# Attention + MoE kernel: start-up loads, norm/gate schedule, slot zeroing, routing step and a PSUM bank assignment rearranged

A Trainium2 kernel in raw Bass, reviewed for correctness before it was run.

## The reference

~~~python
import numpy as np
import jax
import jax.numpy as jnp
def _softmax(x, axis=-1):
    return jax.nn.softmax(x, axis=axis)
def _gelu(x):
    return jax.nn.gelu(x, approximate=True)
def _silu(x):
    return jax.nn.silu(x)
def _sigmoid(x):
    return jax.nn.sigmoid(x)
def _layernorm(x, axis=-1, eps=1e-05):
    m = jnp.mean(x, axis=axis, keepdims=True)
    v = jnp.var(x, axis=axis, keepdims=True)
    return (x - m) / jnp.sqrt(v + eps)
def _scatter_add(tgt, idx, src, axis=0):
    return tgt.at[idx].add(src)
def _segment_sum(src, seg, n):
    return jax.ops.segment_sum(src, seg, n)
kernel_name = 'mk_prb_d1_jaxref_r8_fd708a'
def setup_inputs(seed: int=0):
    np.random.seed(seed)
    _w = jnp.asarray
    def _L0_attn_setup():
        import jax, jax.numpy as jnp
        import numpy as np
        N_HEADS = 16
        LOCAL_WINDOW = 64
        ROPE_BASE = 10000.0
        def _rotate_half(x):
            x1 = x[..., 0::2]
            x2 = x[..., 1::2]
            return jnp.stack((-x2, x1), axis=-1).reshape(x.shape)
        def _rope_cache(T, hd, dtype):
            half = hd // 2
            inv_freq = 1.0 / ROPE_BASE ** (jnp.arange(half, dtype=dtype) / half)
            t = jnp.arange(T, dtype=dtype)
            freqs = t[:, None] * inv_freq[None, :]
            cos = jnp.repeat(jnp.cos(freqs), 2, axis=-1)
            sin = jnp.repeat(jnp.sin(freqs), 2, axis=-1)
            return (cos, sin)
        key = jax.random.key(seed)
        k1, k2, k3, k4 = jax.random.split(key, 4)
        B, T, C = (2, 256, 128)
        x = jax.random.normal(k1, (B, T, C), dtype=jnp.float32)
        Wqkv = jax.random.normal(k2, (3 * C, C), dtype=jnp.float32) * 0.02
        Wproj = jax.random.normal(k3, (C, C), dtype=jnp.float32) * 0.02
        bproj = jax.random.normal(k4, (C,), dtype=jnp.float32) * 0.02
        return {'x': x, 'Wqkv': Wqkv, 'Wproj': Wproj, 'bproj': bproj}
    _L0_attn_in = _L0_attn_setup()
    def _L0_ffn_setup():
        import jax, jax.numpy as jnp
        import numpy as np
        NUM_EXPERTS = 8
        TOP_K = 2
        D = 128
        H = 4 * D
        B, S = (4, 256)
        key = jax.random.key(seed)
        ks = jax.random.split(key, 8)
        s = 0.02
        return {'x': jax.random.normal(ks[0], (B, S, D), dtype=jnp.float32), 'gate_w': jax.random.normal(ks[1], (NUM_EXPERTS, D), dtype=jnp.float32) * s, 'gate_b': jnp.zeros((NUM_EXPERTS,), dtype=jnp.float32), 'w1': jax.random.normal(ks[2], (NUM_EXPERTS, D, H), dtype=jnp.float32) * s, 'b1': jnp.zeros((NUM_EXPERTS, H), dtype=jnp.float32), 'w2': jax.random.normal(ks[3], (NUM_EXPERTS, H, D), dtype=jnp.float32) * s, 'b2': jnp.zeros((NUM_EXPERTS, D), dtype=jnp.float32)}
    _L0_ffn_in = _L0_ffn_setup()
    _d = {'L0_attn_x': _L0_attn_in['x'], 'L0_attn_Wqkv': _L0_attn_in['Wqkv'], 'L0_attn_Wproj': _L0_attn_in['Wproj'], 'L0_attn_bproj': _L0_attn_in['bproj'], 'L0_ffn_gate_w': _L0_ffn_in['gate_w'], 'L0_ffn_gate_b': _L0_ffn_in['gate_b'], 'L0_ffn_w1': _L0_ffn_in['w1'], 'L0_ffn_b1': _L0_ffn_in['b1'], 'L0_ffn_w2': _L0_ffn_in['w2'], 'L0_ffn_b2': _L0_ffn_in['b2']}
    _x0 = _d['L0_attn_x']
    _d['L0_attn_x'] = jax.random.normal(jax.random.fold_in(jax.random.key(seed), 1), (32, 256, 128), dtype=_x0.dtype)
    del _x0
    return _d
def reference(L0_attn_x, L0_attn_Wqkv, L0_attn_Wproj, L0_attn_bproj, L0_ffn_gate_w, L0_ffn_gate_b, L0_ffn_w1, L0_ffn_b1, L0_ffn_w2, L0_ffn_b2):
    def _L0_attn_ref(x, Wqkv, Wproj, bproj):
        import jax, jax.numpy as jnp
        import numpy as np
        N_HEADS = 16
        LOCAL_WINDOW = 64
        ROPE_BASE = 10000.0
        def _rotate_half(x):
            x1 = x[..., 0::2]
            x2 = x[..., 1::2]
            return jnp.stack((-x2, x1), axis=-1).reshape(x.shape)
        def _rope_cache(T, hd, dtype):
            half = hd // 2
            inv_freq = 1.0 / ROPE_BASE ** (jnp.arange(half, dtype=dtype) / half)
            t = jnp.arange(T, dtype=dtype)
            freqs = t[:, None] * inv_freq[None, :]
            cos = jnp.repeat(jnp.cos(freqs), 2, axis=-1)
            sin = jnp.repeat(jnp.sin(freqs), 2, axis=-1)
            return (cos, sin)
        B, T, C = x.shape
        H = N_HEADS
        hd = C // H
        qkv = (x @ Wqkv.T).reshape(B, T, 3, H, hd).transpose(2, 0, 3, 1, 4)
        q, k, v = (qkv[0], qkv[1], qkv[2])
        cos, sin = _rope_cache(T, hd, x.dtype)
        cos = cos[None, None]
        sin = sin[None, None]
        q = q * cos + _rotate_half(q) * sin
        k = k * cos + _rotate_half(k) * sin
        scale = 1.0 / jnp.sqrt(jnp.asarray(hd, dtype=x.dtype))
        scores = jnp.einsum('bhqd,bhkd->bhqk', q, k) * scale
        i = jnp.arange(T)[:, None]
        j = jnp.arange(T)[None, :]
        allow = (j <= i) & (jnp.abs(i - j) <= LOCAL_WINDOW)
        scores = jnp.where(allow[None, None], scores, jnp.asarray(-jnp.inf, dtype=x.dtype))
        attn = jax.nn.softmax(scores, axis=-1)
        y = jnp.einsum('bhqk,bhkd->bhqd', attn, v)
        y = y.transpose(0, 2, 1, 3).reshape(B, T, C)
        return y @ Wproj.T + bproj
    def _L0_ffn_ref(x, gate_w, gate_b, w1, b1, w2, b2):
        import jax, jax.numpy as jnp
        import numpy as np
        NUM_EXPERTS = 8
        TOP_K = 2
        D = 128
        H = 4 * D
        B, S = (4, 256)
        orig_shape = x.shape
        xf = x.reshape(-1, orig_shape[-1])
        gates = xf @ gate_w.T + gate_b
        weights, indices = jax.lax.top_k(gates, TOP_K)
        weights = jax.nn.softmax(weights, axis=-1)
        out = jnp.zeros_like(xf)
        for e in range(NUM_EXPERTS):
            w_e = jnp.sum(weights * (indices == e), axis=-1, keepdims=True)
            h = jax.nn.gelu(xf @ w1[e] + b1[e], approximate=False)
            out = out + w_e * (h @ w2[e] + b2[e])
        return out.reshape(orig_shape)
    x = L0_attn_x
    xn = _layernorm(x, axis=-1)
    x = x + _L0_attn_ref(xn, L0_attn_Wqkv, L0_attn_Wproj, L0_attn_bproj) + _L0_ffn_ref(xn, L0_ffn_gate_w, L0_ffn_gate_b, L0_ffn_w1, L0_ffn_b1, L0_ffn_w2, L0_ffn_b2)
    return x
_drawn_inputs = setup_inputs
def setup_inputs(seed=0):
    import zlib
    import numpy as np
    out = dict(_drawn_inputs(seed))
    spreads = {'L0_ffn_gate_b': (0.0, 0.1), 'L0_ffn_b1': (0.0, 0.48), 'L0_ffn_b2': (0.0, 0.1)}
    factors = {'L0_attn_Wqkv': 6.39, 'L0_attn_Wproj': 6.27, 'L0_attn_bproj': 2.773}
    for name, (base, spread) in spreads.items():
        noise = np.random.default_rng([zlib.crc32(name.encode()), seed]).standard_normal(out[name].shape)
        drawn = base * np.exp(spread * noise) if base else spread * noise
        out[name] = jnp.asarray(drawn.astype(out[name].dtype))
    for name, factor in factors.items():
        out[name] = (out[name] * factor).astype(out[name].dtype)
    return out
~~~

## The kernel before

This version passed the check below.

~~~python
import concourse.bass as bass
from concourse import mybir
from contextlib import ExitStack
ENGINES = ("tensor", "vector", "scalar", "gpsimd", "sync")
class Queues:
    def __init__(self, sems):
        self.sems = sems
        self.count = {name: 0 for name in sems}
        self.lists = {e: [] for e in ENGINES}
        self.waited = {e: {} for e in ENGINES}
    def wait(self, eng, *marks):
        for mark in marks:
            if mark is None:
                continue
            name, value = mark
            if self.waited[eng].get(name, 0) < value:
                self.waited[eng][name] = value
                self.lists[eng].append(("wait", name, value))
    def put(self, eng, fn, *marks, inc=True):
        self.wait(eng, *marks)
        if not inc:
            self.lists[eng].append(("run", fn, None, 0))
            return None
        self.count[eng] += 1
        self.lists[eng].append(("run", fn, eng, 1))
        return (eng, self.count[eng])
    def dma(self, eng, sem, fn, *marks):
        self.wait(eng, *marks)
        self.count[sem] += 16
        self.lists[eng].append(("run", fn, sem, 16))
        return (sem, self.count[sem])
    def emit(self, name, eng):
        for what, *rest in self.lists[name]:
            if what == "wait":
                eng.wait_ge(self.sems[rest[0]], rest[1])
            else:
                fn, sem, n = rest
                ins = fn(eng)
                if sem is not None:
                    ins.then_inc(self.sems[sem], n)
def attention_moe_kernel(nc, x, wqkv, wproj, bproj, gate_w, gate_b, w1, b1, w2, b2, cf, cb, out):
    f32 = mybir.dt.float32
    bf16 = mybir.dt.bfloat16
    i32 = mybir.dt.int32
    ALU = mybir.AluOpType
    ACT = mybir.ActivationFunctionType
    AX = mybir.AxisListType
    P = 128
    NT = 64
    NB = 32
    NE = 8
    SL = 256
    NS = 64 + 7
    F = 512
    NEG = -3.0e38
    EPS = 1e-5
    SCALE = 8.0 ** -0.5
    CUT = 28
    NW = 4
    NV = 6
    GRP = 8
    Dst = [nc.dram_tensor(f"stack_{i}", (2, 6, P, 256), bf16).ap() for i in range(3)]
    Md = nc.dram_tensor("maxima", (2, 48, P), bf16).ap()
    Xs = nc.dram_tensor("slots_x", (NS * SL, P), f32).ap()
    Ys = nc.dram_tensor("slots_y", (NS * SL, P), f32).ap()
    ctx = ExitStack()
    with ctx:
        def sb(name, shape, dt=f32):
            return ctx.enter_context(nc.sbuf_tensor(name, shape, dt))
        xr = sb("xr", [P, NT, P])
        xn = sb("xn", [P, NT, P])
        xnT = sb("xnT", [P, NT * P])
        wq_s = sb("wq_s", [P, 384])
        wp_s = sb("wp_s", [P, P])
        gw_s = sb("gw_s", [P, NE])
        bp_s = sb("bp_s", [P, P])
        gb_s = sb("gb_s", [P, NE])
        cf_s = sb("cf_s", [P, 128 + 1024 + 8 + NS])
        cb_s = sb("cb_s", [P, 7 * 128], bf16)
        identf = cf_s[:, 0:128]
        cosT = cf_s[:, 128:640].rearrange("p (t c) -> p t c", t=2)
        sinT = cf_s[:, 640:1152].rearrange("p (t c) -> p t c", t=2)
        iota8 = cf_s[:, 1152:1160]
        starts = cf_s[:, 1160:1160 + NS]
        identb = cb_s[:, 0:128]
        maskS = [cb_s[:, 128:256], cb_s[:, 256:384]]
        maskT = [cb_s[:, 384:512], cb_s[:, 512:640]]
        upper = cb_s[:, 640:768]
        onesb = cb_s[:, 768:896]
        bst = sb("bst", [P, 2, 6])
        mv = sb("mv", [P, NT, 2])
        nw = sb("nw", [P, 3, GRP])
        rs = sb("rs", [P, NT])
        ra = sb("ra", [P, 2, 256])
        rb = sb("rb", [P, 2, 256])
        rc = sb("rc", [P, 2, 256])
        sp = sb("sp", [P, 2, 2, 3, 256], bf16)
        r1 = sb("r1", [P, 2, 512])
        Qs = sb("Qs", [P, 3, 8 * 256], bf16)
        Ks = sb("Ks", [P, 3, 8 * 256], bf16)
        V = sb("V", [P, NV, 3, 16, 9])
        mx = sb("mx", [P, 2, 16])
        mr = sb("mr", [P, 2, 16])
        ms = sb("ms", [P, 2, 48], bf16)
        mT = sb("mT", [48, 2, P], bf16)
        PT = sb("PT", [P, 2, 1024])
        Os = sb("Os", [P, 2, 512])
        rd = sb("rd", [P, 2, 16])
        ys = sb("ys", [P, 2, P])
        yT = sb("yT", [P, 2, P])
        wv_ = xn[:, 0:8 * NW, :].rearrange("p (n a b) c -> p n a (b c)", n=NW, a=2)
        w1b, w2b = wv_[:, :, 0, :], wv_[:, :, 1, :]
        b1b = sb("b1b", [P, NW, 4])
        b2b = xn[:, 32:32 + NW, :]
        tmp = sb("tmp", [P, 4, F])
        xs = xn[:, 36:44, :].rearrange("p (n a) c -> p n a c", a=2)
        xsT = xn[:, 44:50, :].rearrange("p (n a) c -> p n (a c)", a=2)
        hb = sb("hb", [P, 2, 4, SL])
        yb = xn[:, 50:54, :].rearrange("p (n a) c -> p n a c", a=2)
        G = sb("G", [P, NT * NE])
        t1, t2, tot, inc_ = (tmp[:, i, :] for i in range(4))
        zer = hb[:, 0, :, :].rearrange("p a b -> p (a b)")
        oh1 = hb[:, 1, 0:2, :].rearrange("p a b -> p (a b)")
        oh2 = hb[:, 1, 2:4, :].rearrange("p a b -> p (a b)")
        Mb = sb("Mb", [P, NT * NE], bf16)
        m1 = sb("m1", [P, NT])
        m2 = sb("m2", [P, NT])
        ix = sb("ix", [P, NT])
        pe_ = sb("pe_", [P, NT])
        pw = sb("pw", [P, 2, NT])
        pof = sb("pof", [P, 2, NT])
        pos = sb("pos", [P, 2, NT], i32)
        c8 = sb("c8", [P, 6, NE])
        ones8 = sb("ones8", [P, NT])
        te = sb("te", [P, 2, NS])
        tei = sb("tei", [P, NS], i32)
        g1 = sb("g1", [P, 2, 2, P])
        o1 = sb("o1", [P, 2, P])
        o2 = sb("o2", [P, 2, P])
        ps = ctx.enter_context(nc.psum_tensor("ps", [P, 8, 512], f32))
        names = list(ENGINES[:4]) + ["d_c", "d_xr"] + [f"d_x{g}" for g in range(NT // GRP)] \
            + ["d_z", "d_sc0", "d_sc1"] \
            + [f"d_w{i}" for i in range(3)] + [f"d_r{i}" for i in range(3)] + [f"d_m{i}" for i in range(2)] \
            + [f"d_e{i}" for i in range(4)] + [f"d_ew{i}" for i in range(NW)] + [f"d_v{i}" for i in range(2)] + [f"d_ey{i}" for i in range(2)] \
            + [f"d_g{i}" for i in range(2)] + [f"d_o{i}" for i in range(2)]
        sems = {n: ctx.enter_context(nc.semaphore("s_" + n)) for n in names}
        Q = Queues(sems)
        block = ctx.enter_context(nc.Block())
        bank = {b: [] for b in range(8)}
        def mm(o, l, r, start=True, stop=True, marks=(), inc=False):
            return Q.put("tensor", lambda e: e.matmul(o, l, r, start=start, stop=stop, skip_group_check=True),
                         *marks, inc=inc)
        def tr(o, i, ident, marks=(), inc=False):
            return Q.put("tensor", lambda e: e.transpose(o, i, ident), *marks, inc=inc)
        def act(o, i, f, marks=(), **kw):
            return Q.put("scalar", lambda e: e.activation(o, i, f, **kw), *marks)
        def tt(eng, o, a, b, op, *marks):
            return Q.put(eng, lambda e: e.tensor_tensor(o, a, b, op), *marks)
        def ts(eng, o, a, s1, s2, op0, op1, *marks):
            return Q.put(eng, lambda e: e.tensor_scalar(o, a, s1, s2, op0, op1), *marks)
        def ts1(eng, o, a, s1, op0, *marks):
            return Q.put(eng, lambda e: e.tensor_scalar(o, a, s1, None, op0), *marks)
        def stt(eng, o, a, s, b, op0, op1, *marks):
            return Q.put(eng, lambda e: e.scalar_tensor_tensor(out=o, in0=a, scalar=s, in1=b, op0=op0, op1=op1),
                         *marks)
        def cp(eng, o, i, *marks):
            return Q.put(eng, lambda e: e.tensor_copy(o, i), *marks)
        d_c = None
        cb_f = hb[:, 1, :, :].rearrange("p a b -> p (a b)")[:, 0:896]
        for o, i in ((cf_s[:], cf), (cb_f, cb), (wq_s[:], wqkv), (wp_s[:], wproj), (gw_s[:], gate_w),
                     (bp_s[:], bproj.partition_broadcast(P)), (gb_s[:], gate_b.partition_broadcast(P))):
            d_c = Q.dma("scalar", "d_c", lambda e, o=o, i=i: e.dma_start(o, i))
        xv = x.rearrange("(t p) c -> p t c", p=P)
        d_x = [Q.dma("sync", f"d_x{g}", lambda e, g=g: e.dma_start(xr[:, g * GRP:(g + 1) * GRP, :],
                                                                xv[:, g * GRP:(g + 1) * GRP, :]))
               for g in range(NT // GRP)]
        d_b = Q.put("scalar", lambda e: e.activation(cb_s[:], cb_f, ACT.Copy), d_c)
        k0 = Q.put("vector", lambda e: e.memset(zer[:], 0.0))
        vset = Q.put("gpsimd", lambda e: e.memset(V[:].rearrange("p a b h d -> p (a b h) d")[:, :, 8:9], 1.0))
        bank[4] = [Q.put("vector", lambda e: e.memset(ps[:, 4, :], 0.0))]
        k1 = Q.put("gpsimd", lambda e: e.memset(Ks[32:64, :, :], 1.0), vset)
        kset = Q.put("gpsimd", lambda e: e.memset(Ks[96:128, :, :], 1.0), k1)
        oset = Q.put("gpsimd", lambda e: e.memset(ones8[:], 1.0), kset)
        d_z = None
        NZ = NS * SL // 1024
        zv = Xs[0:NZ * 1024, :].rearrange("(n p j) c -> n p (j c)", p=P, j=8)
        for n in range(NZ):
            d_z = Q.dma("sync", "d_z", lambda e, n=n: e.dma_start(zv[n], zer[:]), k0)
        rem = NS * SL - NZ * 1024
        if rem:
            d_z = Q.dma("sync", "d_z", lambda e: e.dma_start(
                Xs[NZ * 1024:NS * SL, :].rearrange("(p j) c -> p (j c)", p=P), zer[:, 0:rem]), k0)
        xn_done, xT_done, stat = {}, {}, {}
        g_done = {}
        def norm(g):
            us = range(g * GRP, (g + 1) * GRP)
            for u in us:
                a = Q.put("vector", lambda e, u=u: e.bn_stats(bst[:, u % 2, :], xr[:, u, :]),
                          d_x[g], stat.get(u - 2))
                stat[u] = Q.put("vector", lambda e, u=u: e.bn_aggr(mv[:, u, :], bst[:, u % 2, :]), a)
            u0 = g * GRP
            var = mv[:, u0:u0 + GRP, 1]
            y, a_, b_ = nw[:, 0, :], nw[:, 1, :], rs[:, u0:u0 + GRP]
            k = ts1("vector", a_, var, EPS, ALU.add, stat[u0 + GRP - 1])
            k = ts1("vector", y.bitcast(i32), a_.bitcast(i32), 1, ALU.logical_shift_right, k)
            k = ts("vector", b_.bitcast(i32), y.bitcast(i32), -1.0, float(0x5f3759df), ALU.mult, ALU.add, k)
            for _ in range(3):
                k = tt("vector", y, b_, b_, ALU.mult, k)
                k = tt("vector", y, y, a_, ALU.mult, k)
                k = ts("vector", y, y, -0.5, 1.5, ALU.mult, ALU.add, k)
                k = tt("vector", b_, b_, y, ALU.mult, k)
            for u in us:
                xn_done[u] = ts("vector", xn[:, u, :], xr[:, u, :], mv[:, u, 0:1], rs[:, u:u + 1],
                                ALU.subtract, ALU.mult, k)
        def gates(g):
            for q in range(GRP // 4):
                u0 = g * GRP + 4 * q
                for j in range(4):
                    k = tr(ps[:, 7, j * P:(j + 1) * P], xn[:, u0 + j, :], identf,
                           [xn_done[u0 + j], d_c, *bank[7]], inc=(j == 3))
                e = act(xnT[:, u0 * P:(u0 + 4) * P], ps[:, 7, :], ACT.Copy, [k])
                bank[7] = [e]
                for j in range(4):
                    u = u0 + j
                    xT_done[u] = e
                    k = mm(ps[:, 5, (u % GRP) * NE:(u % GRP + 1) * NE], xnT[:, u * P:(u + 1) * P], gw_s[:],
                           marks=[e, *bank[5]], inc=True)
            gv = G[:, g * GRP * NE:(g + 1) * GRP * NE].rearrange("p (t e) -> p t e", e=NE)
            g_done[g] = tt("vector", gv, ps[:, 5, 0:GRP * NE].rearrange("p (t e) -> p t e", e=NE),
                           gb_s[:].unsqueeze(1).broadcast_to((P, GRP, NE)), ALU.add, k, d_c)
            bank[5] = [g_done[g]]
        def b64(ap):
            return ap.unsqueeze(1).broadcast_to((P, NT, NE))
        def b8(ap):
            return ap.unsqueeze(2).broadcast_to((P, NT, NE))
        def v3(t):
            return t[:].rearrange("p (t e) -> p t e", e=NE)
        def route():
            k = g_done[NT // GRP - 1]
            io = ts1("vector", c8[:, 5, :], iota8, -8.0, ALU.add)
            def pick(src, mtop, oh, k):
                k = Q.put("vector", lambda e: e.reduce_max(mtop[:], v3(src), AX.X), k)
                mk = k
                k = tt("vector", v3(t1), v3(src), b8(mtop[:]), ALU.is_equal, k)
                k = stt("vector", v3(t1), v3(t1), -8.0, b64(iota8), ALU.mult, ALU.add, k)
                k = Q.put("vector", lambda e: e.tensor_reduce(ix[:], v3(t1), AX.X, ALU.min), k)
                k = tt("vector", v3(oh), b64(c8[:, 5, :]), b8(ix[:]), ALU.is_equal, k, io, d_b)
                return k, mk
            k, _ = pick(G, m1, oh1, k)
            k = stt("vector", v3(t2), v3(oh1), NEG, v3(G), ALU.mult, ALU.add, k)
            k, mk = pick(t2, m2, oh2, k)
            kw = tt("vector", pe_[:], m2[:], m1[:], ALU.subtract, mk)
            kx = act(pe_[:], pe_[:], ACT.Exp, [kw])
            kM = tt("vector", Mb[:], oh1[:], oh2[:], ALU.add, k)
            kr = mm(ps[:, 5, :], upper, Mb[:], marks=[kM, d_b, *bank[5]], inc=True)
            kt = mm(ps[:, 6, :], onesb, Mb[:], marks=[*bank[6]], inc=True)
            k1_ = ts1("vector", m1[:], pe_[:], 1.0, ALU.add, kx, kw)
            k1_ = Q.put("vector", lambda e: e.reciprocal(pw[:, 0, :], m1[:]), k1_)
            kp = tt("vector", pw[:, 1, :], pe_[:], pw[:, 0, :], ALU.mult, k1_)
            k = cp("vector", tot[:], ps[:, 6, :], kt)
            bank[6] = [k]
            for ex in range(NE):
                ke = Q.put("vector", lambda e, ex=ex: e.tensor_tensor_scan(
                    v3(inc_)[:, :, ex], ones8[:], v3(tot)[:, :, ex], 0.0, ALU.mult, ALU.add), k, oset)
            k = ts1("vector", c8[:, 0, :], v3(inc_)[:, NT - 1, :], float(SL - 1), ALU.add, ke)
            k = cp("vector", c8[:, 1, :].bitcast(i32), c8[:, 0, :], k)
            k = ts1("vector", c8[:, 2, :].bitcast(i32), c8[:, 1, :].bitcast(i32), 8, ALU.logical_shift_right, k)
            k = ts1("vector", c8[:, 3, :], c8[:, 2, :].bitcast(i32), float(SL), ALU.mult, k)
            k = Q.put("vector", lambda e: e.tensor_tensor_scan(c8[:, 4, :], ones8[:, 0:NE], c8[:, 3, :], 0.0,
                                                              ALU.mult, ALU.add), k)
            kend = k
            k = tt("vector", c8[:, 0, :], c8[:, 4, :], c8[:, 3, :], ALU.subtract, k)
            k = tt("vector", t1[:], inc_[:], tot[:], ALU.subtract, k)
            k = tt("vector", t1[:], t1[:], ps[:, 5, :], ALU.add, k, kr)
            bank[5] = [k]
            k = tt("vector", v3(t1), v3(t1), b64(c8[:, 0, :]), ALU.add, k)
            kpos = k
            for n, oh in enumerate((oh1, oh2)):
                k = tt("vector", t2[:], t1[:], oh[:], ALU.mult, kpos, k)
                k = Q.put("vector", lambda e, n=n: e.reduce_sum(pof[:, n, :], v3(t2), AX.X), k)
            kpos = cp("vector", pos[:], pof[:], k)
            k = ts1("vector", te[:, 0, :], starts, c8[:, 4, 0:1], ALU.is_ge, kend)
            for ex in range(1, NE - 1):
                k = stt("vector", te[:, ex % 2, :], starts, c8[:, 4, ex:ex + 1], te[:, (ex - 1) % 2, :],
                        ALU.is_ge, ALU.add, k)
            kte = cp("vector", tei[:], te[:, (NE - 2) % 2, :], k)
            return kpos, kp, kte
        routed = {}
        nsc = [0, 0]
        def scatter(u, n):
            i = (2 * u + n) % 2
            nsc[i] += 1
            return Q.dma("gpsimd", f"d_sc{i}", lambda e: e.indirect_dma_start(
                out=Xs, out_offset=bass.IndirectOffsetOnAxis(ap=pos[:, n, u:u + 1], axis=0),
                in_=xn[:, u, :], in_offset=None), routed['pos'], d_z, xn_done[u])
        rope_done, qk_done, split_done, stw, stk, vdone = {}, {}, {}, {}, {}, {}
        mst = {}
        mT_done, mload, exp_done, pv_done, st_done, red_done, os_done = {}, {}, {}, {}, {}, {}, {}
        msp, mx_done, att_done, s_done, trq = {}, {}, {}, {}, {}
        rbd, r1d, mrd, rcp, ysd, yTd, ph = {}, {}, {}, {}, {}, {}, {}
        def qkv(u):
            b, t = divmod(u, 2)
            c0 = u * P
            k = mm(ps[:, 5, 0:384], xnT[:, c0:c0 + P], wq_s[:], marks=[xT_done[u], d_c, *bank[5]], inc=(t == 0))
            if t == 1:
                k = mm(ps[:, 5, 384:512], xnT[:, c0 - 64:c0 + 64], wq_s[:, 256:384], inc=True)
            s = u % 2
            qk = ps[:, 5, 0:256].rearrange("p (a i r h) -> p a i r h", a=2, i=4, r=2)
            a = tt("vector", ra[:, s, :], ps[:, 5, 0:256], cosT[:, t, :], ALU.mult, k, rope_done.get(u - 2))
            bo = rb[:, s, :].rearrange("p (a r h) -> p a r h", a=8, r=2)
            so = sinT[:, t, :].rearrange("p (a r h) -> p a r h", a=8, r=2)
            qs = ps[:, 5, 0:256].rearrange("p (a r h) -> p a r h", a=8, r=2)
            b0 = tt("vector", bo[:, :, 0, :], qs[:, :, 1, :], so[:, :, 0, :], ALU.mult)
            b1_ = tt("vector", bo[:, :, 1, :], qs[:, :, 0, :], so[:, :, 1, :], ALU.mult)
            vb = b % NV
            if t == 0:
                v = act(V[:, vb, 0, :, 0:8], ps[:, 5, 256:384].rearrange("p (h d) -> p h d", d=8), ACT.Copy,
                        [k, vset, pv_done.get((2 * (b - NV) + 1, 1)), b1_])
            else:
                v = act(V[:, vb, 1:3, :, 0:8], ps[:, 5, 256:512].rearrange("p (a h d) -> p a h d", a=2, d=8),
                        ACT.Copy, [k, vset, b1_])
            vdone[u] = v
            bank[5] = [b1_, v]
            rope_done[u] = tt("vector", rc[:, s, :], ra[:, s, :], rb[:, s, :], ALU.add, b1_, trq.get(u - 2))
            rbd[u] = b1_
        def qkt(b):
            for t in range(2):
                u = 2 * b + t
                for a in range(2):
                    k = tr(ps[:, 6, a * 256 + t * P:a * 256 + (t + 1) * P], rc[:, u % 2, a * P:(a + 1) * P], identf,
                           [rope_done[u], *bank[6]], inc=(a == 1))
                trq[u] = k
            s = b % 2
            hi = act(sp[:, s, :, 0, :], ps[:, 6, :].rearrange("p (a t) -> p a t", a=2), ACT.Copy,
                     [k, stw.get(b - 2)])
            r = tt("vector", r1[:, s, :].rearrange("p (a t) -> p a t", a=2),
                   ps[:, 6, :].rearrange("p (a t) -> p a t", a=2), sp[:, s, :, 0, :], ALU.subtract, hi,
                   split_done.get(b - 2))
            bank[6] = [r]
            rv = r1[:, s, :].rearrange("p (a t) -> p a t", a=2)
            mid = act(sp[:, s, :, 1, :], rv, ACT.Copy, [r, stw.get(b - 2)])
            lo = tt("gpsimd", sp[:, s, :, 2, :], rv, sp[:, s, :, 1, :], ALU.subtract, mid)
            split_done[b] = lo
            D = Dst[b % 3]
            Dv = D.rearrange("a s c t -> a c s t")
            for a, (d0, n, s0) in ((0, (0, 3, 0)), (0, (3, 2, 0)), (0, (5, 1, 0))):
                stw[b] = Q.dma("sync", f"d_w{b % 3}", lambda e, d0=d0, n=n: e.dma_start(
                    Dv[0, :, d0:d0 + n, :], sp[:, s, 0, 0:n, :]), lo, stk.get(b - 3))
            for d0, n, s0 in ((0, 3, 0), (3, 2, 1), (5, 1, 2)):
                stw[b] = Q.dma("sync", f"d_w{b % 3}", lambda e, d0=d0, n=n, s0=s0: e.dma_start(
                    Dv[1, :, d0:d0 + n, :], sp[:, s, 1, s0:s0 + 1, :].broadcast_to((P, n, 256))))
        def load(b):
            s = b % 3
            D = Dst[b % 3]
            for a, T in ((0, Qs), (1, Ks)):
                Dv = D[a].rearrange("s (d h) t -> (s d) (h t)", h=16)
                for g in range(2):
                    stk[b] = Q.dma("sync", f"d_r{s}", lambda e, g=g, T=T, Dv=Dv: e.dma_start(
                        T[64 * g:64 * g + 48, s, :], Dv[:, g * 2048:(g + 1) * 2048]),
                        stw[b], kset, st_done.get((2 * (b - 3) + 1, 1)))
        def scores(u, g):
            b, t = divmod(u, 2)
            s = b % 3
            p0 = 64 * g
            for c in range(2):
                o = ps[:, c, :].rearrange("p (h k) -> p h k", h=4)
                mm(o, identb, maskS[t].unsqueeze(1).broadcast_to((P, 4, P)), True, False,
                   [*bank[c], d_b, stk[b]])
            for c in range(2):
                for h4 in range(4):
                    hh = 4 * c + h4
                    if t == 0:
                        k = mm(ps[:, c, h4 * P:(h4 + 1) * P], Qs[p0:p0 + 48, s, hh * 256:hh * 256 + P],
                               Ks[p0:p0 + 48, s, hh * 256:hh * 256 + P], False, True, inc=(hh == 7))
                        continue
                    for blk in range(2):
                        j = 2 * t + blk
                        w0 = max(0, 64 * (j - 1))
                        k = mm(ps[64 * blk:64 * blk + 64, c, h4 * P:(h4 + 1) * P],
                               Qs[p0:p0 + 48, s, hh * 256 + 64 * j:hh * 256 + 64 * j + 64],
                               Ks[p0:p0 + 48, s, hh * 256 + w0:hh * 256 + w0 + P], False, True,
                               inc=(hh == 7 and blk == 1))
            m = Q.put("vector", lambda e: e.tensor_reduce(
                mx[:, u % 2, 8 * g:8 * g + 8], ps[:, 0:2, :].rearrange("p c (h k) -> p (c h) k", k=P), AX.X,
                ALU.max, negate=True), k, mrd.get(u - 2))
            bank[0] = bank[1] = [m]
            if g == 1:
                red_done[u] = m
        def msplit(u):
            m = red_done[u]
            s2 = u % 2
            mv3 = ms[:, s2, :]
            h_ = cp("vector", mv3[:, 0:16], mx[:, s2, :], m, mT_done.get(u - 2))
            r = tt("vector", mr[:, s2, :], mx[:, s2, :], mv3[:, 0:16], ALU.subtract, h_, msp.get(u - 2))
            mrd[u] = r
            m_ = cp("vector", mv3[:, 16:32], mr[:, s2, :], r)
            msp[u] = tt("vector", mv3[:, 32:48], mr[:, s2, :], mv3[:, 16:32], ALU.subtract, m_)
        def shift(u):
            b, t = divmod(u, 2)
            s2 = u % 2
            pb = ps[0:48, 5, 0:64].bitcast(bf16)
            k = tr(pb, ms[:, s2, :], identb, [msp[u], *bank[5], d_b], inc=True)
            mT_done[u] = k
            c = act(mT[:, s2, :], pb, ACT.Copy, [k, mst.get(u - 2)])
            bank[5] = [c]
            mst[u] = Q.dma("sync", f"d_v{s2}", lambda e: e.dma_start(Md[s2], mT[:, s2, :]), c, mload.get(u - 2))
            for g in range(2):
                mload[u] = Q.dma("sync", f"d_m{s2}", lambda e, g=g: e.dma_start(
                    Qs[64 * g + 48:64 * g + 51, b % 3, :].rearrange("p (h t) -> p h t", h=8)[:, :, t * P:(t + 1) * P],
                    Md[s2].rearrange("(a h) t -> a h t", a=3)[:, 8 * g:8 * g + 8, :]),
                    mst[u], st_done.get((2 * (b - 3) + 1, 1)))
        def scoresT(u, g):
            b, t = divmod(u, 2)
            s = b % 3
            p0 = 64 * g
            for c in range(2):
                o = ps[:, 2 + c, :].rearrange("p (h q) -> p h q", h=4)
                mm(o, identb, maskT[t].unsqueeze(1).broadcast_to((P, 4, P)), True, False,
                   [*bank[2 + c], mload[u], stk[b]])
            for c in range(2):
                for h4 in range(4):
                    hh = 4 * c + h4
                    wins = [(0, 0, P)] if t == 0 else [(64, 128, 64), (128, 192, 64)]
                    for w, q0, n in wins:
                        k = mm(ps[:, 2 + c, h4 * P + q0 - t * P:h4 * P + q0 - t * P + n],
                               Ks[p0:p0 + 51, s, hh * 256 + w:hh * 256 + w + P],
                               Qs[p0:p0 + 51, s, hh * 256 + q0:hh * 256 + q0 + n], False, True,
                               inc=(hh == 7 and (w, q0, n) == wins[-1]))
            st_done[(u, g)] = k
            i = (2 * u + g) % 2
            e = act(PT[:, i, :], ps[:, 2:4, :].rearrange("p c k -> p (c k)"), ACT.Exp,
                    [k, pv_done.get((u - 1, g))], scale=SCALE)
            bank[2] = bank[3] = [e]
            exp_done[(u, g)] = e
        def pv(u, g):
            b, t = divmod(u, 2)
            i = (2 * u + g) % 2
            vb = b % NV
            for hh in range(8):
                h = 8 * g + hh
                s_, j_ = divmod(h, 4)
                wins = [(0, 0, P)] if t == 0 else [(2, 0, 64), (1, 64, 64)]
                for w, q0, n in wins:
                    k = mm(ps[32 * j_:32 * j_ + 9, 4, s_ * P + q0:s_ * P + q0 + n],
                           V[:, vb, w, h, :], PT[:, i, hh * P + q0:hh * P + q0 + n],
                           marks=[exp_done[(u, g)], vdone[2 * b + t], *(bank[4] if g == 0 else [])],
                           inc=(hh == 7 and (w, q0, n) == wins[-1]))
            pv_done[(u, g)] = k
            if g == 1:
                os_done[u] = act(Os[:, u % 2, :], ps[:, 4, :], ACT.Copy, [k, rcp.get(u - 2)])
                bank[4] = [os_done[u]]
        def out_a(u):
            s = u % 2
            for j in range(4):
                k = tr(ps[:, 6, j * P:(j + 1) * P], Os[:, s, j * P:(j + 1) * P], identf, [os_done[u], *bank[6]],
                       inc=(j == 3))
            rcp[u] = k
            ov = ps[:, 6, :].rearrange("p (h d) -> p h d", d=32)
            r = Q.put("vector", lambda e: e.reciprocal(rd[:, s, :], ov[:, :, 8]), k, ysd.get(u - 2))
            ysd[u] = y = tt("vector", ys[:, s, :].rearrange("p (h d) -> p h d", d=8), ov[:, :, 0:8],
                            rd[:, s, :].unsqueeze(2).broadcast_to((P, 16, 8)), ALU.mult, r, yTd.get(u - 2))
            bank[6] = [y]
        def out_b(u):
            s = u % 2
            k = tr(ps[:, 7, 0:P], ys[:, s, :], identf, [ysd[u], *bank[7]], inc=True)
            yTd[u] = k
            c = act(yT[:, s, :], ps[:, 7, 0:P], ACT.Copy, [k, ph.get(u - 2)])
            bank[7] = [c]
        def out_c(u):
            s = u % 2
            c = bank[7]
            k = mm(ps[:, 7, 128:256], yT[:, s, :], wp_s[:], marks=[*c], inc=True)
            ph[u] = k
            att_done[u] = tt("vector", xr[:, u, :], ps[:, 7, 128:256], xr[:, u, :], ALU.add, k)
            bank[7] = [att_done[u]]
        xsT_done, xs_ld, w_ld, gel, y_done, h_done, s1_done, s2_done, xt_pe = {}, {}, {}, {}, {}, {}, {}, {}, {}
        y_st, b_ld = {}, {}
        bankH = {"last": None}
        def eload(i, first):
            def loads(e):
                return e.dma_start(xs[:, i % 4, :, :], Xs[i * SL:(i + 1) * SL, :].rearrange("(s p) c -> p s c", p=P))
            xs_ld[i] = Q.dma("sync", f"d_e{i % 4}", loads, *first, xt_pe.get(i - 4))
        def wload(i, first):
            s = i % NW
            vals = {}
            def la(e):
                vals["e"] = e.value_load(tei[0:1, i:i + 1], min_val=0, max_val=NE - 1)
                return e.dma_start(w1b[:, s, :], w1[bass.ds(vals["e"], 1), :, :].rearrange("a p f -> p (a f)"))
            def lb(e):
                return e.dma_start(w2b[:, s, :], w2[bass.ds(vals["e"], 1), :, :].rearrange("a (p c) d -> p (a c d)", c=4))
            def lc(e):
                return e.dma_start(b1b[:, s, :], b1[bass.ds(vals["e"], 1), :].rearrange("a (p c) -> p (a c)", c=4))
            def ld(e):
                return e.dma_start(b2b[:, s, :], b2[bass.ds(vals["e"], 1), :].broadcast_to((P, P)))
            Q.dma("sync", f"d_ew{s}", la, routed['te'], *first, s1_done.get(i - NW))
            Q.dma("sync", f"d_ew{s}", lb, s2_done.get(i - NW))
            Q.dma("sync", f"d_ew{s}", lc, gel.get((i - NW, 3)))
            w_ld[i] = Q.dma("sync", f"d_ew{s}", ld, y_done.get(i - NW))
            b_ld[i] = tt("gpsimd", b2b[:, s, :], b2b[:, s, :], bp_s[:], ALU.add, w_ld[i], d_c)
        def etr(i):
            s = i % 2
            bk = 7
            for j in range(2):
                k = tr(ps[:, bk, j * P:(j + 1) * P], xs[:, i % 4, j, :], identf, [xs_ld[i], *bank[bk]], inc=(j == 1))
            xt_pe[i] = k
            xsT_done[i] = cp("vector", xsT[:, i % 3, :], ps[:, bk, 0:SL], k, s1_done.get(i - 3))
            bank[bk] = [xsT_done[i]]
        def up(i):
            s = i % 2
            sw = i % NW
            wv = w1b[:, sw, :].rearrange("p (f c) -> p f c", c=4)
            for c in range(4):
                bk = 2 * s + c // 2
                o = ps[:, bk, (c % 2) * SL:(c % 2 + 1) * SL]
                k = mm(o, wv[:, :, c], xsT[:, i % 3, :], marks=[w_ld[i], xsT_done[i], *(bank[bk] if c % 2 == 0 else [])],
                       inc=True)
                if c % 2 == 1:
                    for cc in (c - 1, c):
                        oo = ps[:, bk, (cc % 2) * SL:(cc % 2 + 1) * SL]
                        gel[(i, cc)] = act(hb[:, s, cc, :], oo, ACT.Gelu, [k, s2_done.get(i - 2)],
                                           bias=b1b[:, sw, cc:cc + 1])
                    bank[bk] = [gel[(i, c)]]
            s1_done[i] = k
        def down(i):
            s = i % 2
            bk = 5 + s
            sw = i % NW
            for j in range(2):
                for c in range(4):
                    k = mm(ps[:, bk, j * P:(j + 1) * P], hb[:, s, c, j * P:(j + 1) * P], w2b[:, sw, c * P:(c + 1) * P],
                           c == 0, c == 3, marks=[gel[(i, 3)], *(bank[bk] if j == 0 and c == 0 else [])],
                           inc=(j == 1 and c == 3))
            s2_done[i] = k
            y_done[i] = tt("vector", yb[:, s, :, :], ps[:, bk, 0:SL].rearrange("p (j d) -> p j d", j=2),
                           b2b[:, sw, :].unsqueeze(1).broadcast_to((P, 2, P)), ALU.add, k, b_ld[i], y_st.get(i - 2))
            bank[bk] = [y_done[i]]
            y_st[i] = Q.dma("sync", f"d_ey{s}", lambda e: e.dma_start(
                Ys[i * SL:(i + 1) * SL, :].rearrange("(s p) c -> p s c", p=P), yb[:, s, :, :]), y_done[i])
        def experts(first):
            for i in range(3):
                eload(i, first)
                wload(i, first)
            etr(0)
            etr(1)
            up(0)
            for i in range(NS):
                if i + 3 < NS:
                    eload(i + 3, first)
                    wload(i + 3, first)
                if i + 2 < NS:
                    etr(i + 2)
                if i + 1 < NS:
                    up(i + 1)
                down(i)
        comb, o_st, gat, o1d = {}, {}, {}, {}
        def combine(u):
            s = u % 2
            for n in range(2):
                gat[u] = Q.dma("gpsimd", f"d_g{s}", lambda e, n=n: e.indirect_dma_start(
                    out=g1[:, s, n, :], out_offset=None, in_=Ys,
                    in_offset=bass.IndirectOffsetOnAxis(ap=pos[:, n, u:u + 1], axis=0)),
                    y_st[NS - 1], y_st[NS - 2], comb.get(u - 2))
            k = stt("vector", o1[:, s, :], g1[:, s, 0, :], pw[:, 0, u:u + 1], xr[:, u, :], ALU.mult, ALU.add,
                    gat[u], att_done[u], routed['weights'], comb.get(u - 2))
            comb[u] = stt("vector", o2[:, s, :], g1[:, s, 1, :], pw[:, 1, u:u + 1], o1[:, s, :], ALU.mult, ALU.add,
                          k, o_st.get(u - 2))
            o_st[u] = Q.dma("sync", f"d_o{s}", lambda e: e.dma_start(out[u * P:(u + 1) * P, :], o2[:, s, :]), comb[u])
        def on(v):
            return 0 <= v < NT
        todo = [(u, n) for u in range(NT) for n in range(2)]
        ready = list(range(NT))
        last_sc = {}
        norm(0)
        norm(1)
        gates(0)
        for n in range(-8, NT + 2):
            if on(n):
                scoresT(n, 0)
            if on(n - 1):
                pv(n - 1, 1)
            if on(n + 2):
                scores(n + 2, 0)
            if n % 2 == 0 and on(n + 6):
                qkt((n + 6) // 2)
            if on(n + 8):
                qkv(n + 8)
            if n % 2 == 0 and on(n + 4):
                load((n + 4) // 2)
            if on(n + 2):
                scores(n + 2, 1)
            if on(n - 1):
                out_a(n - 1)
            if on(n + 2):
                msplit(n + 2)
            if on(n):
                scoresT(n, 1)
            if on(n - 1):
                out_b(n - 1)
            if on(n):
                pv(n, 0)
            if on(n - 1):
                out_c(n - 1)
            if on(n + 2):
                shift(n + 2)
            if n + 10 < NT // GRP:
                norm(n + 10)
            if 1 <= n + 9 < NT // GRP:
                gates(n + 9)
            if n == 0:
                routed["pos"], routed["weights"], routed["te"] = route()
            if n > 0:
                for _ in range(5):
                    if todo:
                        u, k = todo.pop(0)
                        last_sc[k] = scatter(u, k)
            if n == CUT:
                assert not todo
                experts([last_sc[0], last_sc[1]])
            if n > CUT:
                for _ in range(2):
                    if ready and ready[0] < n - 1:
                        combine(ready.pop(0))
        while ready:
            combine(ready.pop(0))
        Q.wait("sync", o_st[NT - 1], o_st[NT - 2])
        @block.sync
        def _(e):
            Q.emit("sync", e)
        @block.tensor
        def _(e):
            Q.emit("tensor", e)
        @block.vector
        def _(e):
            Q.emit("vector", e)
        @block.scalar
        def _(e):
            Q.emit("scalar", e)
        @block.gpsimd
        def _(e):
            Q.emit("gpsimd", e)
def _constants():
    import numpy as np
    half = 4
    inv = (1.0 / np.float32(10000.0) ** (np.arange(half, dtype=np.float32) / np.float32(half))).astype(np.float32)
    fr = (np.arange(256, dtype=np.float32)[:, None] * inv[None, :]).astype(np.float32)
    cos, sin = np.cos(fr).astype(np.float32), np.sin(fr).astype(np.float32)
    d = np.arange(8)
    sign = np.where(d % 2 == 0, -1.0, 1.0).astype(np.float32)
    C = np.repeat(cos[:, d // 2], 16, axis=1)
    S = np.repeat(sin[:, d // 2] * sign, 16, axis=1)
    C = np.concatenate([C, C], 1).reshape(2, 128, 256).transpose(1, 0, 2).reshape(128, 512)
    S = np.concatenate([S, S], 1).reshape(2, 128, 256).transpose(1, 0, 2).reshape(128, 512)
    one = np.ones((128, 1), np.float32)
    cf = np.concatenate([np.eye(128, dtype=np.float32), C, S, one * np.arange(8, dtype=np.float32),
                         one * (256.0 * np.arange(71, dtype=np.float32))], 1)
    bad = -3.0e38
    def allowed(q, k):
        return (k <= q) & (q - k <= 64)
    r = np.arange(128)
    mS, mT = [], []
    for t in range(2):
        q = (128 * t + r)[:, None]
        w0 = np.maximum(0, 64 * (2 * t + r // 64 - 1))[:, None]
        mS.append(np.where(allowed(q, w0 + r[None, :]), 0.0, bad))
        w = np.where(t == 0, 0, 64 * (2 * t + r // 64 - 1))[None, :]
        mT.append(np.where(allowed((128 * t + r)[None, :], w + r[:, None]), 0.0, bad))
    up = (r[:, None] < r[None, :]).astype(np.float32)
    cb = np.concatenate([np.eye(128), *mS, *mT, up, np.ones((128, 128))], 1).astype(np.float32)
    return np.ascontiguousarray(cf.astype(np.float32)), np.ascontiguousarray(cb)
def kernel(**inputs):
    import numpy as _np
    import concourse.bacc as _bacc
    from concourse import mybir as _mybir
    from concourse.bass_utils import run_bass_kernel_spmd as _run
    g = {k: _np.asarray(v) for k, v in inputs.items()}
    wq = g["L0_attn_Wqkv"].reshape(3, 16, 8, 128)
    wq = _np.concatenate([wq[0].transpose(1, 0, 2).reshape(128, 128), wq[1].transpose(1, 0, 2).reshape(128, 128),
                          wq[2].reshape(128, 128)], 0).T
    cf, cb = _constants()
    arrays = {
        "x": g["L0_attn_x"].reshape(8192, 128), "wqkv": wq, "wproj": g["L0_attn_Wproj"].T,
        "bproj": g["L0_attn_bproj"], "gate_w": g["L0_ffn_gate_w"].T, "gate_b": g["L0_ffn_gate_b"],
        "w1": g["L0_ffn_w1"], "b1": g["L0_ffn_b1"], "w2": g["L0_ffn_w2"], "b2": g["L0_ffn_b2"], "cf": cf, "cb": cb}
    arrays = {"in_" + k: _np.ascontiguousarray(v) for k, v in arrays.items()}
    nc = _bacc.Bacc("TRN2", target_bir_lowering=False, num_devices=1)
    args = [nc.dram_tensor(k, a.shape, _mybir.dt.from_np(a.dtype), kind="ExternalInput").ap()
            for k, a in arrays.items()]
    o = nc.dram_tensor("out_0", (8192, 128), _mybir.dt.float32, kind="ExternalOutput").ap()
    attention_moe_kernel(nc, *args, o)
    r = _run(nc, [arrays], core_ids=[0])
    return r.results[0]["out_0"].reshape(32, 256, 128)
~~~

## The change

The change shortens start-up. Of the constants, those needed at once are loaded first. The other constants get their own semaphore, and the bf16 conversion of the masks moves from ScalarE to GpSimd. Norms, gates and the zeroing of the slot buffer are spread over the attention steps, so routing moves to step 6 and the experts to step 33. The output transposes move from PSUM bank 6 to bank 7, so they no longer contend with the q/k transposes, and they are issued earlier in each step.

~~~diff
--- before.py
+++ after.py
@@ -54,9 +54,10 @@
     F = 512
     NEG = -3.0e38
     EPS = 1e-5
     SCALE = 8.0 ** -0.5
-    CUT = 28
+    ROUTE = 6
+    CUT = 33
     NW = 4
     NV = 6
     GRP = 8
     Dst = [nc.dram_tensor(f"stack_{i}", (2, 6, P, 256), bf16).ap() for i in range(3)]
@@ -137,9 +138,9 @@
         g1 = sb("g1", [P, 2, 2, P])
         o1 = sb("o1", [P, 2, P])
         o2 = sb("o2", [P, 2, P])
         ps = ctx.enter_context(nc.psum_tensor("ps", [P, 8, 512], f32))
-        names = list(ENGINES[:4]) + ["d_c", "d_xr"] + [f"d_x{g}" for g in range(NT // GRP)] \
+        names = list(ENGINES[:4]) + ["d_c", "d_k"] + [f"d_x{g}" for g in range(NT // GRP)] \
             + ["d_z", "d_sc0", "d_sc1"] \
             + [f"d_w{i}" for i in range(3)] + [f"d_r{i}" for i in range(3)] + [f"d_m{i}" for i in range(2)] \
             + [f"d_e{i}" for i in range(4)] + [f"d_ew{i}" for i in range(NW)] + [f"d_v{i}" for i in range(2)] + [f"d_ey{i}" for i in range(2)] \
             + [f"d_g{i}" for i in range(2)] + [f"d_o{i}" for i in range(2)]
@@ -164,33 +165,36 @@
             return Q.put(eng, lambda e: e.scalar_tensor_tensor(out=o, in0=a, scalar=s, in1=b, op0=op0, op1=op1),
                          *marks)
         def cp(eng, o, i, *marks):
             return Q.put(eng, lambda e: e.tensor_copy(o, i), *marks)
-        d_c = None
         cb_f = hb[:, 1, :, :].rearrange("p a b -> p (a b)")[:, 0:896]
-        for o, i in ((cf_s[:], cf), (cb_f, cb), (wq_s[:], wqkv), (wp_s[:], wproj), (gw_s[:], gate_w),
-                     (bp_s[:], bproj.partition_broadcast(P)), (gb_s[:], gate_b.partition_broadcast(P))):
+        xv = x.rearrange("(t p) c -> p t c", p=P)
+        d_x = {}
+        def xload(g):
+            d_x[g] = Q.dma("sync", f"d_x{g}", lambda e: e.dma_start(xr[:, g * GRP:(g + 1) * GRP, :],
+                                                                    xv[:, g * GRP:(g + 1) * GRP, :]))
+        xload(0)
+        for o, i in ((cf_s[:, 0:128], cf[:, 0:128]), (gw_s[:], gate_w), (wq_s[:], wqkv),
+                     (gb_s[:], gate_b.partition_broadcast(P)), (cf_s[:, 128:], cf[:, 128:])):
             d_c = Q.dma("scalar", "d_c", lambda e, o=o, i=i: e.dma_start(o, i))
-        xv = x.rearrange("(t p) c -> p t c", p=P)
-        d_x = [Q.dma("sync", f"d_x{g}", lambda e, g=g: e.dma_start(xr[:, g * GRP:(g + 1) * GRP, :],
-                                                                xv[:, g * GRP:(g + 1) * GRP, :]))
-               for g in range(NT // GRP)]
-        d_b = Q.put("scalar", lambda e: e.activation(cb_s[:], cb_f, ACT.Copy), d_c)
+        for o, i in ((cb_f, cb), (wp_s[:], wproj), (bp_s[:], bproj.partition_broadcast(P))):
+            d_k = Q.dma("scalar", "d_k", lambda e, o=o, i=i: e.dma_start(o, i), d_c)
+        for g in range(1, NT // GRP):
+            xload(g)
         k0 = Q.put("vector", lambda e: e.memset(zer[:], 0.0))
         vset = Q.put("gpsimd", lambda e: e.memset(V[:].rearrange("p a b h d -> p (a b h) d")[:, :, 8:9], 1.0))
         bank[4] = [Q.put("vector", lambda e: e.memset(ps[:, 4, :], 0.0))]
         k1 = Q.put("gpsimd", lambda e: e.memset(Ks[32:64, :, :], 1.0), vset)
         kset = Q.put("gpsimd", lambda e: e.memset(Ks[96:128, :, :], 1.0), k1)
         oset = Q.put("gpsimd", lambda e: e.memset(ones8[:], 1.0), kset)
-        d_z = None
+        d_b = Q.put("gpsimd", lambda e: e.tensor_copy(cb_s[:], cb_f), d_k)
         NZ = NS * SL // 1024
         zv = Xs[0:NZ * 1024, :].rearrange("(n p j) c -> n p (j c)", p=P, j=8)
-        for n in range(NZ):
-            d_z = Q.dma("sync", "d_z", lambda e, n=n: e.dma_start(zv[n], zer[:]), k0)
-        rem = NS * SL - NZ * 1024
-        if rem:
-            d_z = Q.dma("sync", "d_z", lambda e: e.dma_start(
-                Xs[NZ * 1024:NS * SL, :].rearrange("(p j) c -> p (j c)", p=P), zer[:, 0:rem]), k0)
+        zero = {}
+        def clear(n):
+            rows = min(1024, NS * SL - n * 1024)
+            o = zv[n] if n < NZ else Xs[NZ * 1024:NS * SL, :].rearrange("(p j) c -> p (j c)", p=P)
+            zero["end"] = Q.dma("sync", "d_z", lambda e: e.dma_start(o, zer[:, 0:rows]), k0)
         xn_done, xT_done, stat = {}, {}, {}
         g_done = {}
         def norm(g):
             us = range(g * GRP, (g + 1) * GRP)
@@ -291,9 +295,9 @@
             i = (2 * u + n) % 2
             nsc[i] += 1
             return Q.dma("gpsimd", f"d_sc{i}", lambda e: e.indirect_dma_start(
                 out=Xs, out_offset=bass.IndirectOffsetOnAxis(ap=pos[:, n, u:u + 1], axis=0),
-                in_=xn[:, u, :], in_offset=None), routed['pos'], d_z, xn_done[u])
+                in_=xn[:, u, :], in_offset=None), routed['pos'], zero['end'], xn_done[u])
         rope_done, qk_done, split_done, stw, stk, vdone = {}, {}, {}, {}, {}, {}
         mst = {}
         mT_done, mload, exp_done, pv_done, st_done, red_done, os_done = {}, {}, {}, {}, {}, {}, {}
         msp, mx_done, att_done, s_done, trq = {}, {}, {}, {}, {}
@@ -451,16 +455,16 @@
                 bank[4] = [os_done[u]]
         def out_a(u):
             s = u % 2
             for j in range(4):
-                k = tr(ps[:, 6, j * P:(j + 1) * P], Os[:, s, j * P:(j + 1) * P], identf, [os_done[u], *bank[6]],
+                k = tr(ps[:, 7, j * P:(j + 1) * P], Os[:, s, j * P:(j + 1) * P], identf, [os_done[u], *bank[7]],
                        inc=(j == 3))
             rcp[u] = k
-            ov = ps[:, 6, :].rearrange("p (h d) -> p h d", d=32)
+            ov = ps[:, 7, :].rearrange("p (h d) -> p h d", d=32)
             r = Q.put("vector", lambda e: e.reciprocal(rd[:, s, :], ov[:, :, 8]), k, ysd.get(u - 2))
             ysd[u] = y = tt("vector", ys[:, s, :].rearrange("p (h d) -> p h d", d=8), ov[:, :, 0:8],
                             rd[:, s, :].unsqueeze(2).broadcast_to((P, 16, 8)), ALU.mult, r, yTd.get(u - 2))
-            bank[6] = [y]
+            bank[7] = [y]
         def out_b(u):
             s = u % 2
             k = tr(ps[:, 7, 0:P], ys[:, s, :], identf, [ysd[u], *bank[7]], inc=True)
             yTd[u] = k
@@ -468,9 +472,9 @@
             bank[7] = [c]
         def out_c(u):
             s = u % 2
             c = bank[7]
-            k = mm(ps[:, 7, 128:256], yT[:, s, :], wp_s[:], marks=[*c], inc=True)
+            k = mm(ps[:, 7, 128:256], yT[:, s, :], wp_s[:], marks=[*c, d_k], inc=True)
             ph[u] = k
             att_done[u] = tt("vector", xr[:, u, :], ps[:, 7, 128:256], xr[:, u, :], ALU.add, k)
             bank[7] = [att_done[u]]
         xsT_done, xs_ld, w_ld, gel, y_done, h_done, s1_done, s2_done, xt_pe = {}, {}, {}, {}, {}, {}, {}, {}, {}
@@ -495,9 +499,9 @@
             Q.dma("sync", f"d_ew{s}", la, routed['te'], *first, s1_done.get(i - NW))
             Q.dma("sync", f"d_ew{s}", lb, s2_done.get(i - NW))
             Q.dma("sync", f"d_ew{s}", lc, gel.get((i - NW, 3)))
             w_ld[i] = Q.dma("sync", f"d_ew{s}", ld, y_done.get(i - NW))
-            b_ld[i] = tt("gpsimd", b2b[:, s, :], b2b[:, s, :], bp_s[:], ALU.add, w_ld[i], d_c)
+            b_ld[i] = tt("gpsimd", b2b[:, s, :], b2b[:, s, :], bp_s[:], ALU.add, w_ld[i], d_k)
         def etr(i):
             s = i % 2
             bk = 7
             for j in range(2):
@@ -570,9 +574,8 @@
         todo = [(u, n) for u in range(NT) for n in range(2)]
         ready = list(range(NT))
         last_sc = {}
         norm(0)
-        norm(1)
         gates(0)
         for n in range(-8, NT + 2):
             if on(n):
                 scoresT(n, 0)
@@ -585,31 +588,35 @@
             if on(n + 8):
                 qkv(n + 8)
             if n % 2 == 0 and on(n + 4):
                 load((n + 4) // 2)
-            if on(n + 2):
-                scores(n + 2, 1)
             if on(n - 1):
                 out_a(n - 1)
             if on(n + 2):
+                scores(n + 2, 1)
+            if on(n + 2):
                 msplit(n + 2)
+            if on(n - 1):
+                out_b(n - 1)
             if on(n):
                 scoresT(n, 1)
-            if on(n - 1):
-                out_b(n - 1)
             if on(n):
                 pv(n, 0)
             if on(n - 1):
                 out_c(n - 1)
             if on(n + 2):
                 shift(n + 2)
-            if n + 10 < NT // GRP:
-                norm(n + 10)
-            if 1 <= n + 9 < NT // GRP:
-                gates(n + 9)
-            if n == 0:
+            if 1 <= n + 3 < NT // GRP:
+                norm(n + 3)
+            if 1 <= n + 2 < NT // GRP:
+                gates(n + 2)
+            if -3 <= n:
+                for m in range(2 * (n + 3), 2 * (n + 3) + 2):
+                    if m <= NZ:
+                        clear(m)
+            if n == ROUTE:
                 routed["pos"], routed["weights"], routed["te"] = route()
-            if n > 0:
+            if n > ROUTE:
                 for _ in range(5):
                     if todo:
                         u, k = todo.pop(0)
                         last_sc[k] = scatter(u, k)
~~~

## The check

The check is the build for the chip, then a run in the instruction-level simulator with its race detector on. The run must end, and the outputs must be finite and agree with the reference within bounds. The ways it can end:

A. it passes
B. a data race: two accesses to the same memory (SBUF, PSUM or DRAM) that nothing orders, a PSUM bank conflict among them
C. a semaphore race: a wait that different increments can meet, or an increment or clear that is not ordered with a wait and can change what the wait sees
D. deadlock or hang: instructions wait on each other for ever, whether the build finds the cycle, the simulator stops, or the run times out
E. NaN or inf turns up in an output or on the way
F. wrong values: finite, but they differ from the reference by more than the check allows
G. a read of memory that was never written or still holds another tile's data, or an access out of bounds
H. the build refuses the kernel: no space, an operand or instruction that the hardware rules do not allow, or a check of the builder such as low-precision accumulation
I. the chip stops the program with an error

## The review, before the run

**Deadlock.** `Queues` appends to each engine list in generation order, and every mark comes from an operation generated earlier. No cycle can form as long as each dictionary entry exists when it is read.
- `norm(g)` is generated at n=g-3, `gates(g)` at n=g-2, and `qkv(8g)` at n=8g-8. For g=1 these are -2, -1 and 0, and larger g has more slack.
- `gates(7)` falls at n=5, before `route()` at n=6, which reads `g_done[7]`.

**Slot zeroing.** `NS*SL` is 18176, so NZ=17 and 768 rows remain.
- `clear(m)` runs for m=0..17 over n=-3..5. The last call uses `rows`=768, which matches `(p j) c` with j=6.
- `zero['end']` is read when a scatter is generated, first at n=7, so it holds the full 18*16=288. No scatter can use a partial count.
- `zer` is `hb[:,0]`, which is next written by the Gelu of `up(0)`. That follows d_z → scatters → `first` → `xs_ld` → `etr` → `up`, so the zero source is not overwritten early.

**Scatter and experts.** There are 128 scatters at five per step from n=7, so they finish at n=32. `assert not todo` holds at CUT=33. `last_sc[0]` and `last_sc[1]` carry the final counts of `d_sc0` and `d_sc1`. The weight and slot loads that overlay `xn` therefore follow every scatter and, through routing, every gate transpose. `combine` has 32 steps of two, n=34..65, and `att_done[u]` already exists for u<n-1.

**Constant loads.** `d_c` is five DMAs and every use waits for 80. `d_k` is three DMAs and every use waits for 48.
- Identity, gate weights, Wqkv, gate bias, cos/sin, iota and starts are all under `d_c`. PE waits for it in `gates(0)`, VectorE in `g_done[0]`.
- `wp_s` is guarded by `marks=[*c, d_k]`, and `bp_s` by `b_ld`'s `d_k`.
- `cb_s` is written by the fifth GpSimd operation. `scores`, `shift` and `route` wait on `d_b`. `scoresT` has no such mark, but PE has already waited in `scores` two steps earlier.
- `oh1`/`oh2` reuse the staging area `cb_f`, and their write still lists `d_b`.
- The GpSimd copy from fp32 to bf16 touches SBUF only, and -3.0e38 stays finite in bf16.

**Bank 7, the place that deserves the least trust.** The PSUM page of the Trainium skill says two engines on one bank and quadrant at once is an error, so the chain has to be closed.
- `out_a` transposes wait on `bank[7]`. The reciprocal waits on them, and the multiply `y` waits on the reciprocal.
- `out_b`'s transpose waits on `y`, and the ScalarE copy `c` waits on that transpose.
- `out_c`'s matmul waits on `c`, and `att_done` waits on the matmul. The next `out_a`, `gates` or `etr` waits on `att_done`.
- `gates` and `etr` are never generated between `out_a` and `out_c`, and both replace `bank[7]` with their last reader.
- Each transpose or matmul here is a complete single group, so no partial sum can be lost.

**Bank 6.** It is left with `qkt`, `route`'s `kt` and `down`. In `qkt`, `r` waits on `hi`, so the single mark `[r]` covers both readers. Dropping `out_a` removes a wait, but `sp`, `r1` and `rc` have their own marks (`stw`, `split_done`, `trq`).

**Bank 5.** `gates` now comes after `shift`, which leaves `[c]`. `route` leaves `[k]` for the next `qkv`.

**Reused SBUF.** `Os`, `rd`, `ys` and `yT` keep their u-2 marks. `nw` is shared by all norms, but its next write waits on a later `stat` count on the same semaphore. `xr` is changed in place by `out_c(8g)` at n=8g+1, long after `norm(g)`. The order of `pv(n-1,1)` before `scoresT(n,1)` is unchanged, so the `PT` mark exists.

**Build and numerics.** SBUF sizes and the semaphore count are unchanged, since `d_k` replaces the unused `d_xr`. `cf[:, 128:]` and `cf_s[:, 128:]` are both 1103 wide. The arithmetic is the same as before.

A 94, B 2, C 1, D 0.5, E 0.5, F 0.5, G 0.5, H 0.8, I 0.2
Forecast: A.

## The result

The version passed the check.

## Why

The printed version before the change passed, and this one passed. No run with a part left out is shown, so every slip named below was worked out from the code and not run.

**Bank 7.** `out_a` now writes all 512 columns, so it must follow the previous `out_c`. Its transposes take `[os_done[u], *bank[7]]`, and `out_c` left `bank[7] = [att_done[u]]`. After that, `y` follows the reciprocal, `out_b` waits on `ysd[u]`, `out_c` waits on the ScalarE copy, and `att_done` waits on the matmul.

Had the entry mark stayed `*bank[6]`, nothing would have made the transposes wait for the last VectorE read of bank 7 in the steps without `qkt` from step 9 on. Up to step 7, the `bank[5]` mark that `qkv` waits on (`g_done`, then the `k` of `route`) comes later in the VectorE queue and covers it. In a step with `qkt`, the mark `[r]` comes later in the VectorE queue and would have covered it. A bank race is the likely outcome (not run).

**Routing step.** `gates(n + 2)` reaches group 7 at n=5. `route()` starts from `g_done[NT // GRP - 1]`, so it needs n of at least 5, and `ROUTE = 6` leaves one step spare. At the old step, n=0, that dictionary key would not exist yet and the build would stop (not run).

**Scatter and cut.** The 128 scatters at five a step from n=7 take 26 steps and end at n=32. `assert not todo` then holds at n=33. With the old value of 28, only 22 steps, or 110 scatters, would be done, and the assertion would fail (not run). The loads over `xn` wait for both final scatter counts through `first`, so no scatter source is overwritten.

**Slot zeroing.** `clear(0)` to `clear(17)` are generated from n=-3 to n=5. The first scatter, at n=7, therefore reads `zero['end']` at 18·16 = 288. A mark taken before the last clear would have allowed a zero write to race a scattered row (not run).

**Split constants.** The conversion of `cb_f` waits on `d_k`, which is 48 for all three loads. Waiting on `d_c`, as before, would not have ordered the read of the staging area after its load (not run). PE waits on `d_b` in `scores`, and `d_b` itself follows all of `d_k`. `wp_s` is therefore covered even without the new mark in `out_c`. In `b_ld` the `d_k` mark emits no wait, because GpSimd has already waited for 48 and `Queues.wait` drops repeats.

**Norm buffers.** `nw` is shared by all groups. Each norm's first write to it waits for a newer VectorE count, which implies that the older group has finished.

The pass does not show which of these marks is actually needed, how much slack each one has, or whether start-up became faster.

## On a chip

The pass says nothing about time on a chip, and no timing of either version is shown. The PSUM page of the Trainium skill says that a bank collision on the chip raises an error and returns wrong data; for bank 7 the marks in the code exclude one, but no chip run is shown.

## The review in hindsight

The forecast of A was right. The deciding step was walking bank 7 as a closed chain, from the `out_a` transposes through `y`, the copy and the matmul to `att_done` and on to "the next `out_a`, `gates` or `etr`". The step counts for `gates(7)`, the clears, the scatters and the combines closed the rest, and they agree with the code.

There is one small imprecision. The review says `bp_s` is guarded "by `b_ld`'s `d_k`", but `Queues.wait` drops that wait, because GpSimd already waited for 48 before the `cb_s` copy. The guard is that earlier wait. Likewise `wp_s` is already covered through `d_b`. Neither point changes the verdict.

## What to carry to other kernels

When work moves to another PSUM bank, check that the entry wait, the data address and the mark left behind all name the new bank, and follow the chain round to its next user. When a stage moves to another loop step, recount what it consumes and every later cut that depends on it: here 5, 6, 7, 32 and 33 had to line up. When one load semaphore is split in two, find the new count for every reader, including readers covered only through another engine's wait.
